# A change to a kernel

A Trainium2 kernel in raw Bass. Each change is traced through the code before it is run; then its result is given, and at the end why.

## The inputs

From the reference program:

~~~python
kernel_name = 'mk_vit_tower_d1_tok_img256_r4_03af98'
~~~

The reference program's inputs, by name, type and shape:

~~~text
x: float32 [4, 1, 1024, 64]
L0_tok_d_gamma_batched: float32 [1024, 1024]
L0_tok_Wq: float32 [64, 64]
L0_tok_bq: float32 [64]
L0_tok_Wk: float32 [64, 64]
L0_tok_bk: float32 [64]
L0_tok_Wv: float32 [64, 64]
L0_tok_bv: float32 [64]
L0_tok_Wo: float32 [64, 64]
L0_tok_bo: float32 [64]
L0_tok_prelu_a: float32 []
L0_attn_qkv_w: float32 [64, 192]
L0_attn_qkv_b: float32 [192]
L0_attn_proj_w: float32 [64, 64]
L0_attn_proj_b: float32 [64]
L0_attn_rpb_table: float32 [127, 8]
L0_ffn_gamma: float32 [64]
L0_ffn_beta: float32 [64]
L0_ffn_Wr: float32 [64, 8]
L0_ffn_br: float32 [8]
L0_ffn_W1: float32 [8, 64, 128]
L0_ffn_b1: float32 [8, 128]
L0_ffn_W2: float32 [8, 128, 64]
L0_ffn_b2: float32 [8, 64]
~~~

## The kernel

This version passes the check below. Parts that the changes do not touch are left out, as marked.

~~~python
import math
import numpy as np
import concourse.bass as bass
from concourse import mybir
from contextlib import ExitStack
def vit_tower_kernel(nc, x_t, gamma_t, tok_pack, aug_pack, up_pack, wide_pack, b2_rows, rpb_rev, out):
    fp32 = mybir.dt.float32
    bf16 = mybir.dt.bfloat16
    ALU = mybir.AluOpType
    ACT = mybir.ActivationFunctionType
    AX = mybir.AxisListType.X
    P = 128
    D, N_ALL = x_t.shape
    T = gamma_t.shape[0]
    B = N_ALL // T
    NT = T // P
    HALF = T // 2
# ... lines 18 to 20 left out
    PARTS = 3
    E = b2_rows.shape[0] // PARTS
    HID = wide_pack.shape[0]
    TERMS = 6
    ROWS = TERMS * DH
    UPPER = P // 2
    MAXROWS = ROWS + PARTS
    RING = 4
    VC = 32
# ... lines 30 to 36 left out
    UNITS = B * E
    PHASES = (slice(0, 1), slice(1, B - 1), slice(B - 1, B))
# ... lines 39 to 48 left out
    with ctx:
        def sb(name, shape, dt):
            return ctx.enter_context(nc.sbuf_tensor(name, shape, dt))
        def sem(name):
            return ctx.enter_context(nc.semaphore(name))
# ... lines 54 to 56 left out
        DC = D + 1
# ... lines 58 to 69 left out
        qk_bias = sb("qk_bias", [P, 1], fp32)
        av_b = sb("av_b", [D, P], fp32)
# ... lines 72 to 75 left out
        w2_s = wide_w[:, 0:E * D].rearrange("p (e d) -> p e d", e=E)
        bo_b = wide_w[:, E * D:E * D + D]
        alpha = wide_w[:, E * D + D:E * D + D + 1]
# ... lines 79 to 92 left out
        ident = sb("ident", [P, P], fp32)
# ... lines 94 to 96 left out
        rank = sb("rank", [P, B * NT, E], fp32)
        ones_done = sb("ones_done", [P, 1], fp32)
        zeros = sb("zeros", [P, NT], fp32)
        half_pow = sb("half_pow", [P, NT], fp32)
# ... lines 101 to 107 stand in the diff
        h_all = sb("h_all", [P, B * NT, D], fp32)
        xc = sb("xc", [P, 2, NT, D], fp32)
        sq = sb("sq", [P, NT, D], fp32)
        hn = sb("hn", [P, 2, NT, D], fp32)
# ... lines 112 to 116 left out
        hn_t = sb("hn_t", [P, HALF], fp32)
        qk_h = sb("qk_h", [P, T], bf16)
        qk_rest = sb("qk_rest", [P, T], fp32)
        qk_m = sb("qk_m", [P, T], bf16)
        qk_l = sb("qk_l", [P, T], bf16)
        v_pad = sb("v_pad", [P, NH, NT, VC], fp32)
        q_ring = sb("q_ring", [P, RING, T], bf16)
        k_ring = sb("k_ring", [P, RING, T], bf16)
        x_ring = sb("x_ring", [P, RING, PARTS, P], bf16)
        v_ring = sb("v_ring", [P, RING, NT, VC], fp32)
        probs = sb("probs", [P, 4, T], fp32)
        nmax = sb("nmax", [P, 2, NT], fp32)
        max_rest = sb("max_rest", [P, 2, NT], fp32)
        SQ = VC
# ... lines 131 to 136 left out
        ao_all = sb("ao_all", [P, B, HALF], fp32)
        xf = gamma_sb[:, 0:2, :].rearrange("p a t -> p (a t)").rearrange("p (b n) -> p b n", b=B)
        wt = gamma_sb[:, 3, :].bitcast(bf16).rearrange("p (b n) -> p b n", b=B)
        ye_t = gamma_sb[:, 4, 0:HALF]
# ... lines 141 to 157 left out
        hid = probs[:, 0:2, :]
        hid_w = probs[:, 2:4, :]
        out_s = (y_s, neg_s)
        ps = ctx.enter_context(nc.psum_tensor("ps", [P, 8, 512], fp32))
        tok_w_loaded = sem("tok_w_loaded")
        wide_loaded = sem("wide_loaded")
# ... lines 164 to 178 left out
        tables_ready = sem("tables_ready")
# ... lines 180 to 187 left out
        v_projected = sem("v_projected")
        v_copied = sem("v_copied")
        tok_scored = sem("tok_scored")
        tok_gated = sem("tok_gated")
# ... lines 192 to 198 stand in the diff
        var_ready = sem("var_ready")
        vare_ready = sem("vare_ready")
        rstd_ready = sem("rstd_ready")
        hn_ready = sem("hn_ready")
# ... lines 203 to 207 left out
        bias_turned = sem("bias_turned")
        bias_copied = sem("bias_copied")
# ... lines 210 to 213 left out
        v_pad_ready = sem("v_pad_ready")
# ... lines 215 to 254 left out
        hid_scaled = sem("hid_scaled")
        down_done = sem("down_done")
        ye_copied = sem("ye_copied")
# ... lines 258 to 262 left out
        y_seq = sem("y_seq")
# ... lines 264 to 273 left out
        def v_tile(s):
            return 2 * (s % (NT // 2)) + s // (NT // 2)
# ... lines 276 to 283 left out
        def _(sp):
# ... lines 285 to 287 left out
            def load_x(b):
                for j in range(2):
                    first = T * b + HALF * j
# ... lines 291 to 299 left out
            sp.dma_start(wide_w[:, :], wide_pack).then_inc(wide_loaded, 16)
# ... lines 301 to 313 left out
            def load_operands(g, u):
                for j in range(2):
                    rows = slice(UPPER * j, UPPER * j + ROWS)
# ... lines 317 to 359 left out
            for b in range(B):
                def store_parts(i, parts):
                    for qk, terms in enumerate((Q_TERMS, K_TERMS)):
                        to = qk_scratch[qk, NH * b:NH * (b + 1), :, terms[i], :].rearrange("h d c t -> (h d) c t")
                        sp.dma_start(to, parts[D * qk:D * qk + D, :].rearrange("r (c t) -> r c t", c=1).to_broadcast(
                            [D, to.shape[1], T])).then_inc(qk_stored[i], 16)
# ... lines 366 to 369 left out
                def store_values():
                    sp.wait_ge(v_pad_ready, b + 1)
# ... lines 372 to 429 left out
            for b in range(B):
                halves = 2 if b == B - 1 else 1
                rows = NT // halves
                for i in range(halves):
                    sp.wait_ge(out_ready, b + 1 + i)
                    cols = slice(NT // 2 // halves * i, NT // 2 // halves * (i + 1))
                    for j in range(2):
                        first = NT * b + NT // 2 * j
# ... lines 438 to 443 left out
        def _(pool):
# ... lines 445 to 454 left out
            ones_where(ident[:, :], 0, [[-1, P]], 1).then_inc(ident_ready, 1)
# ... lines 456 to 474 left out
            pool.wait_ge(wide_loaded, 16)
            pool.wait_ge(ident_ready, 1)
            gp.tensor_scalar(proj_diag[:, :], ident[0:D, 0:D], proj_b[0:D, :], None, ALU.mult).then_inc(diag_ready, 1)
            pool.wait_ge(tables_ready, 1)
# ... lines 479 to 484 left out
            def low_part(n):
                pool.wait_ge(qk_r_ready, n + 1)
                pool.wait_ge(qk_m_ready, n + 1)
                pool.wait_ge(qk_stored[2], n * 2 * 16)
                gp.tensor_tensor(qk_l[:, :], qk_rest[:, :], qk_m[:, :], ALU.subtract).then_inc(qk_l_ready, 1)
            def bias_residual(b):
# ... lines 491 to 493 left out
                gp.tensor_tensor(h_b, h_b, proj_bb[:, :].rearrange("p (m d) -> p m d", m=1).to_broadcast([P, NT, D]),
                                 ALU.add).then_inc(h_biased, 1)
# ... lines 496 to 522 left out
            def scale_attention(b):
                pool.wait_ge(ao_loaded[b], 4 * 16)
                gp.tensor_tensor(ao_all[:, b, :], ao_all[:, b, :], inv_all[:, b, :], ALU.mult).then_inc(ao_scaled, 1)
            def square_late(b):
# ... lines 527 to 529 left out
                gp.tensor_tensor(sq[:, :, :], xc[:, n % 2, :, :], xc[:, n % 2, :, :], ALU.mult).then_inc(sq_ready, 1)
# ... lines 531 to 546 left out
        def _(act):
            A = nc.scalar
            def square(n):
                act.wait_ge(xc_ready, n + 1)
                act.wait_ge(var_ready, n)
                A.activation(sq[:, :, :], xc[:, n % 2, :, :], ACT.Square).then_inc(sq_ready, 1)
            def flat(a, b, rows=P):
                return ps[0:rows, a:b, :].rearrange("p a n -> p (a n)")
            def leave_k(b):
                act.wait_ge(k_projected, b + 1)
                if b >= 2:
                    act.wait_ge(tok_scored, (b - 1) * NT)
                A.activation(k_t[:, b % 2, :], flat(5, 7), ACT.Identity, bias=kq_b).then_inc(k_copied, 1)
# ... lines 560 to 566 stand in the diff
                A.activation(hn_t[:, :], ps[:, turn_bank(n), :], ACT.Copy).then_inc(hn_t_copied, 1)
            def high_part(n):
                act.wait_ge(qk_done, n + 1)
                act.wait_ge(bias_copied, 2)
                act.wait_ge(qk_stored[0], n * 2 * 16)
                A.activation(qk_h[:, :], flat(5, 7), ACT.Identity, bias=qk_bias[:, 0:1]).then_inc(qk_h_ready, 1)
            def middle_part(n):
                act.wait_ge(qk_r_ready, n + 1)
                act.wait_ge(qk_stored[1], n * 2 * 16)
                A.activation(qk_m[:, :], qk_rest[:, :], ACT.Copy).then_inc(qk_m_ready, 1)
            def leave_vv(n):
                act.wait_ge(vv_done, n + 1)
                act.wait_ge(v_stored, n * 16)
                for j in range(2):
                    last = A.activation(
                        v_pad[:, :, NT // 2 * j:NT // 2 * (j + 1), 0:DH].rearrange("p h m c -> p m h c"),
                        ps[:, 5, :].rearrange("p (m j h c) -> p j m h c", j=2, h=NH, c=DH)[:, j], ACT.Copy)
                last.then_inc(v_pad_ready, 1)
            act.wait_ge(folded, 1)
            act.wait_ge(zeros_ready, 1)
            A.activation(w_fold[:, :], ps[:, 3, 0:P + 2 * DC + 1], ACT.Copy).then_inc(folded_copied, 1)
            for j in range(2):
                rows = slice(D * j, D * (j + 1))
                A.activation(wvo_d[rows, DC * j:DC * (j + 1)], ps[rows, 3, P:P + DC], ACT.Copy).then_inc(wvo_ready, 1)
            leave_k(0)
# ... lines 592 to 600 stand in the diff
                        A.activation(qkv_vd[rows, rows], qkv_w[rows, 2 * D:3 * D], ACT.Copy).then_inc(vd_ready, 1)
                        A.activation(proj_d[rows, rows], proj_s[rows, :], ACT.Copy).then_inc(proj_d_ready, 1)
                    act.wait_ge(up_loaded, 16)
                    for j in range(2):
                        rows = slice(UPPER * j, UPPER * (j + 1))
                        A.activation(wr_d[rows, E * j:E * (j + 1)], up_w[rows, UPS:UPS + E], ACT.Copy).then_inc(wr_ready, 1)
# ... lines 607 to 623 stand in the diff
            square(B - 1)
            middle_part(B - 2)
            leave_vv(B - 2)
            leave_hn(B - 1)
            high_part(B - 1)
            middle_part(B - 1)
            leave_vv(B - 1)
            def output_copy(it, g, u):
# ... lines 632 to 634 left out
                A.activation(o_t[:, v % 2, :], ps[:, PVB, 0:2 * P], ACT.Copy).then_inc(o_copied[v], 1)
            def attend_act(it, first, last):
                for u in range(RING):
                    g = it * RING + u
                    for s in range(NT):
                        for j in range(2):
# ... lines 641 to 643 left out
                            A.activation(probs[:, s % 4, HALF * j:HALF * (j + 1)], ps[:, key_bank(s, j), :],
                                         ACT.Exp).then_inc(exp_done[j], 1)
                        if s == 1 and not (first and u == 0):
                            output_copy(it, g, u)
                        if last and (u, s) == (RING - 1, NT - 3):
                            act.wait_ge(gap_ready, 1)
                            A.activation(e_gap[:, TILES[0]], gap[:, TILES[0]], ACT.Exp).then_inc(e_gap_ready, 1)
# ... lines 651 to 653 left out
            def gelu(k):
                act.wait_ge(up_done, k + 1)
                if k >= 2:
                    act.wait_ge(hid_scaled, k - 1)
                bank, e = up_bank(k), k % E
                A.activation(hid[:, k % 2, :], ps[:, bank:bank + 2, :].rearrange("p a n -> p (a n)"),
                             ACT.Gelu, bias=b1_s[:, e:e + 1]).then_inc(gelu_done, 1)
            def leave_ye(b):
                act.wait_ge(down_done, E * (b + 1))
                act.wait_ge(ffn_done, b)
                if b < B - 1:
                    A.activation(ye_t, ps[:, 6, :], ACT.Copy).then_inc(ye_copied, 1)
                    return
                for i in range(2):
                    cols = slice(HALF // 2 * i, HALF // 2 * (i + 1))
                    A.activation(ye_t[:, cols], ps[:, 6, cols], ACT.Copy).then_inc(ye_copied, 1)
            def norm_copy(b):
                act.wait_ge(xn_turned, b + 1)
                A.activation(xf[:, b, :], ps[:, 7, :], ACT.Identity, scale=gam_c, bias=bet_c).then_inc(xf_ready, 1)
            def weights_copy(h):
                batches = PHASES[h]
                n = batches.stop - batches.start
                act.wait_ge(w_turned, h + 1)
                A.activation(wt[:, batches, :].rearrange("p b n -> p (b n)"), ps[:, 7, :].bitcast(bf16)[:, 0:n * HALF],
                             ACT.Copy).then_inc(w_t_copied, n)
# ... lines 679 to 685 left out
            for k in range(1, UNITS):
# ... lines 687 to 694 left out
        def _(dve):
# ... lines 696 to 706 left out
            V.tensor_copy(bv_b[:, 0, :], bv_c[0:D, :].to_broadcast([D, P])).then_inc(bv_spread, 1)
            V.tensor_copy(bv_b[:, 1, :], bk_c[0:D, :].to_broadcast([D, P])).then_inc(bv_spread, 1)
            V.memset(half_pow[:, :], -0.5)
            V.memset(zeros[:, :], 0.0)
            V.memset(qk_scale[0:D, :], SCALE)
            V.memset(qk_scale[D:P, :], 1.0).then_inc(tables_ready, 1)
# ... lines 713 to 715 left out
            def bias_high():
                dve.wait_ge(aug_loaded, 3 * 16)
                V.tensor_scalar(qkv_w[:, 0:D], qkv_w[:, 0:D], SCALE, None, ALU.mult).then_inc(qk_scaled, 1)
# ... lines 719 to 727 left out
            def b2_parts(j):
                rows = slice(UPPER * j, UPPER * j + PARTS * E)
                p0, p1, p2 = (b2_p[rows, i, j, :] for i in range(PARTS))
                step(V.tensor_copy(p0, b2_r[rows, :]))
                step(V.tensor_tensor(b2_rest[rows, :], b2_r[rows, :], p0, ALU.subtract))
                step(V.tensor_copy(p1, b2_rest[rows, :]))
                V.tensor_tensor(p2, b2_rest[rows, :], p1, ALU.subtract).then_inc(b2_ready, 1)
            def over_d(m):
                return m.rearrange("p (m o) -> p m o", o=1).to_broadcast([P, NT, D])
            def norm_center(src, n):
                par = n % 2
                step = chain(norm_seq, 2 * n)
                step(V.tensor_reduce(mean[:, par, :], src, AX, ALU.add))
                step(V.tensor_scalar(nmean[:, par, :], mean[:, par, :], -1.0 / D, None, ALU.mult))
                V.tensor_tensor(xc[:, par, :, :], src, over_d(nmean[:, par, :]), ALU.add).then_inc(xc_ready, 1)
            def norm_var(n):
                par = n % 2
                dve.wait_ge(sq_ready, n + 1)
                V.tensor_reduce(var[:, par, :], sq[:, :, :], AX, ALU.add).then_inc(var_ready, 1)
                dve.wait_ge(var_ready, n + 1)
                V.tensor_scalar(vare[:, par, :], var[:, par, :], 1.0 / D if n < B else (1.0 + EPS) / D,
                                EPS if n < B else EPS * EPS, ALU.mult, ALU.add).then_inc(vare_ready, 1)
            def norm_scale(n):
# ... lines 751 to 753 left out
                V.tensor_tensor(hn[:, par, :, :].rearrange("p (c j) d -> p j c d", j=2),
                                xc[:, par, :, :].rearrange("p (j c) d -> p j c d", j=2),
                                rstd[:, par, :].rearrange("p (j c o) -> p j c o", j=2, o=1
                                                          ).to_broadcast([P, 2, NT // 2, D]),
                                ALU.mult).then_inc(hn_ready, 1)
# ... lines 759 to 763 left out
            def turn_maxima(n, par, sent):
                dve.wait_ge(max_split, n + 1)
                if sent is not None:
                    for j in range(2):
                        dve.wait_ge(max_rows[sent[0]][j], sent[1])
                V.transpose(max_t[:, par, :], max_p[:, par, :]).then_inc(max_turned[par], 1)
            def gate(b, s):
                at = b * NT + s
# ... lines 772 to 781 stand in the diff
            def leave_v(b):
                dve.wait_ge(v_projected, b + 1)
                if b == 0:
                    dve.wait_ge(folded_copied, 1)
                if b >= 2:
                    dve.wait_ge(tok_summed, (b - 1) * NT)
                V.tensor_tensor(v_s[:, b % 2, :, :].rearrange("p (a i) d -> p a i d", a=2),
                                ps[:, v_bank(b):v_bank(b) + 2, 0:DC * NT // 2].rearrange("p a (i d) -> p a i d", d=DC),
                                vo_b.rearrange("p (a c d) -> p a c d", a=1, c=1).to_broadcast([P, 2, NT // 2, DC]),
                                ALU.add).then_inc(v_copied, 1)
            def activate(n):
                h_n = h_all[:, NT * n:NT * (n + 1), :]
# ... lines 794 to 808 stand in the diff
            def rest_part(n):
                dve.wait_ge(qk_h_ready, n + 1)
                dve.wait_ge(qk_l_ready, n)
                V.scalar_tensor_tensor(out=qk_rest[:, :], in0=ps[:, 5:7, :].rearrange("p a n -> p (a n)"),
                                       scalar=qk_bias[:, 0:1], in1=qk_h[:, :], op0=ALU.add,
                                       op1=ALU.subtract).then_inc(qk_r_ready, 1)
            def low_part(n):
                dve.wait_ge(qk_r_ready, n + 1)
                dve.wait_ge(qk_m_ready, n + 1)
                dve.wait_ge(qk_stored[2], n * 2 * 16)
                V.tensor_tensor(qk_l[:, :], qk_rest[:, :], qk_m[:, :], ALU.subtract).then_inc(qk_l_ready, 1)
            leave_v(0)
# ... lines 821 to 850 stand in the diff
            first_maxima(1, 2)
            activate(B - 1)
            first_center(B - 1)
            first_maxima(2, 3)
            norm_var(B - 1)
            rest_part(B - 2)
# ... lines 857 to 859 left out
            rest_part(B - 1)
# ... lines 861 to 866 left out
            def add_residual(b):
# ... lines 868 to 871 left out
                V.tensor_tensor(h_v, h_v, ps[:, proj_bank(b), :].rearrange("p (c j d) -> p c j d", j=2, d=D),
                                ALU.add).then_inc(res_seq, 1)
# ... lines 874 to 878 left out
            def scale(b):
                norm_scale(B + b)
            def norm_affine(b):
                dve.wait_ge(xn_turned, b + 1)
                V.tensor_scalar(xf[:, b, :], ps[:, 1, :], gam_c, bet_c, ALU.mult, ALU.add).then_inc(xf_ready, 1)
            def attend_dve(it, first, last):
                for u in range(RING):
                    g = it * RING + u
                    for s in range(NT):
# ... lines 888 to 891 left out
                        if s == 0 and not (last and u == RING - 1):
                            turn_maxima(g + 1, (u + 1) % 2, None if first and u == 0 else
# ... lines 894 to 915 left out
            def logits_bias(b):
                dve.wait_ge(routed, b + 1)
                V.tensor_tensor(lg[:, NT * b:NT * (b + 1), :],
                                ps[:, 7 if b == B - 1 else 0, D * b:D * (b + 1)].rearrange("p (m e) -> p m e", e=E),
                                br_b.rearrange("p (o e) -> p o e", o=1).to_broadcast([P, NT, E]), ALU.add).then_inc(lg_read, 1)
# ... lines 921 to 931 left out
            def two_weights(h):
                dve.wait_ge(e_gap_ready, h + 1)
                step(V.tensor_scalar(tiles(den, h), tiles(e_gap, h), 1.0, None, ALU.add))
                step(V.reciprocal(tiles(w_top1, h), tiles(den, h)))
                step(V.tensor_tensor(tiles(w_top2, h), tiles(w_top1, h), tiles(e_gap, h), ALU.mult))
            def all_weights(h):
                step(V.tensor_tensor(tiles_e(hot1, h), tiles_e(hot1, h), over_e(w_top1, h), ALU.mult))
                step(V.tensor_tensor(tiles_e(hot2, h), tiles_e(hot2, h), over_e(w_top2, h), ALU.mult))
                step(V.tensor_tensor(tiles_e(w_full, h), tiles_e(hot1, h), tiles_e(hot2, h), ALU.add))
# ... lines 941 to 948 left out
            def weights_copy(b):
                dve.wait_ge(w_turned, 1)
                V.tensor_copy(wt[:, b, :], ps[:, 1, :].bitcast(bf16)[:, 0:HALF]).then_inc(w_t_copied, 1)
            for stage, arg in ((add_residual, 0), (center, 0), (add_residual, 1), (variance, 0), (center, 1),
                               (scale, 0), (add_residual, 2), (variance, 1), (norm_affine, 0), (center, 2),
                               (scale, 1), (logits_bias, 0), (variance, 2), (norm_affine, 1), (first_choice, 0),
                               (scale, 2), (logits_bias, 1), (second_top, 0), (norm_affine, 2), (second_choice, 0),
# ... lines 956 to 958 left out
            def residual(b, half):
                whole = b < B - 1
                cols = slice(0, NT // 2) if whole else slice(NT // 4 * half, NT // 4 * (half + 1))
# ... lines 962 to 965 left out
                ye_v = ps[:, bank, P * cols.start:P * cols.stop].rearrange("p (c j d) -> p j c d", j=2, d=D)
                h_v, out_h = (m.rearrange("p (j c) d -> p j c d", j=2)[:, :, cols, :]
                              for m in (h_all[:, NT * b:NT * (b + 1), :], out_s[b % 2][:, :, :]))
                V.tensor_tensor(out_h, ye_v, h_v, ALU.add).then_inc(out_ready, 1)
            WITHIN = {0: [(second_top, 1)], 1: [(second_choice, 1)], 2: [(invert_sums, B - 1)], 4: [(two_weights, 1)], 5: [(all_weights, 1)],
                      6: [(route_parts, 1)], E: [(add_residual, B - 1), (center, B - 1)], E + 1: [(variance, B - 1)],
                      E + 2: [(scale, B - 1)], E + 6: [(logits_bias, B - 1), (first_choice, 2)],
                      E + 7: [(second_top, 2), (second_choice, 2)], 2 * E + 1: [(two_weights, 2), (all_weights, 2)],
                      2 * E + 2: [(route_parts, 2)]}
            for k in range(UNITS):
                dve.wait_ge(gelu_done, k + 1)
# ... lines 977 to 984 stand in the diff
                    residual(k // E - 1, 0)
            for half in range(2):
                residual(B - 1, half)
        @block.tensor
        def _(pe):
            mm = nc.tensor.matmul
            def turn_four(dst_bank, src, done):
                for c in range(NT // 2):
                    last = nc.tensor.transpose(ps[:, dst_bank, P * c:P * (c + 1)], src[:, P * c:P * (c + 1)],
                                               ident[:, :])
                last.then_inc(done, 1)
            def turn(src, bank, done):
                for m in range(NT):
                    c = m % (NT // 2)
                    last = nc.tensor.transpose(ps[0:D, bank + m // (NT // 2), P * c:P * (c + 1)], src(m), ident[:, :])
                last.then_inc(done, 1)
            def warm(times):
                zero = sq[:, :, :].rearrange("p m d -> p (m d)")
                for _ in range(times):
                    mm(ps[:, 4, 0:P], zero[:, 0:P], zero[:, 0:P], start=True, stop=True)
# ... lines 1005 to 1008 left out
            for j in range(2):
                to = ps[D * j:D * (j + 1), 3, :]
                for i in range(2):
                    mm(to[:, D * i:D * (i + 1)], wk_t[0:D, :], wq_t[0:D, :], start=True, stop=True)
                mm(to[:, P:P + D], wv_t[0:D, :], wo_s, start=True, stop=True)
                mm(to[:, P + D:P + DC], wk_t[0:D, :], bq_c[0:D, :], start=True, stop=True)
            for i in range(2):
                mm(ps[D * i:D * (i + 1), 3, P + 2 * DC:P + 2 * DC + 1], wq_t[0:D, :], bk_c[0:D, :], start=True, stop=True)
            mm(ps[:, 3, P + DC:P + DC + D], bv_b[:, 0, :], wo_s, start=True, stop=True)
            mm(ps[:, 3, P + DC + D:P + 2 * DC], bv_b[:, 1, :], bq_c[0:D, :], start=True, stop=True).then_inc(folded, 1)
            def x_half(b, j):
# ... lines 1020 to 1027 stand in the diff
                    last = mm(ps[:, 5 + j, :], wkq_d[D * j:D * (j + 1), :], x_half(b, j), start=True, stop=True)
                last.then_inc(k_projected, 1)
            def project_v(b):
                if b:
                    pe.wait_ge(k_copied, b + 1)
                else:
                    pe.wait_ge(wvo_ready, 2)
                for c in range(NT // 2):
                    first = 2 * DC * (c % 2)
                    last = mm(ps[:, v_bank(b) + c // 2, first:first + 2 * DC], x_rows[:, HALF * b + P * c:HALF * b + P * (c + 1)],
                              wvo_d[:, :], start=True, stop=True)
                last.then_inc(v_projected, 1)
            warm(WARM[1])
            pe.wait_ge(folded_copied, 1)
            project_k(0)
            project_v(0)
            warm(WARM[2])
            def score(at):
                b, s = at // NT, at % NT
                if s == 0:
                    pe.wait_ge(k_copied, b + 1)
                if at == 1:
                    pe.wait_ge(v_copied, 1)
                if at >= 2:
                    pe.wait_ge(tok_gated, at - 1)
                for j in range(2):
                    rows = slice(D * j, D * (j + 1))
                    last = mm(ps[:, 2 * (s % 2) + j, :], k_t[rows, b % 2, P * s:P * (s + 1)], x_half(b, j),
                              start=True, stop=True)
                last.then_inc(tok_scored, 1)
            def retain(at):
                b, s = at // NT, at % NT
                if s == 0:
                    pe.wait_ge(v_copied, b + 1)
# ... lines 1062 to 1082 stand in the diff
                                               hn[:, n % 2, 2 * c:2 * c + 2, :].rearrange("p m d -> p (m d)"),
                                               ident[:, :])
                last.then_inc(hn_turned, 1)
            def project_qk(n):
# ... lines 1087 to 1093 stand in the diff
                    last = mm(ps[:, 5 + j, :], qkv_w[rows, 0:2 * D], hn_t[rows, :], start=True, stop=True)
                last.then_inc(qk_done, 1)
            def project_vv(n):
                pe.wait_ge(qk_r_ready, n + 1)
                if n == 0:
                    pe.wait_ge(vd_ready, 2)
                for c in range(NT // 2):
                    last = mm(ps[:, 5, P * c:P * (c + 1)], hn_t[:, P * c:P * (c + 1)], qkv_vd[:, :], start=True, stop=True)
                last.then_inc(vv_done, 1)
            def turn_bias():
                pe.wait_ge(aug_loaded, 3 * 16)
                pe.wait_ge(pads_ready, 1)
                mm(ps[:, 7, 0:1], qkv_b[:, 0:2 * D], ones_f[0:1, 0:1], start=True, stop=True)
                mm(ps[0:D, 7, P:2 * P], qkv_b[:, 2 * D:3 * D], ones_f[0:1, :], start=True, stop=True
                   ).then_inc(bias_turned, 1)
            def spread_bias():
                pe.wait_ge(bias_copied, 2)
                pe.wait_ge(diag_ready, 1)
                mm(ps[:, 7, 2 * P:2 * P + D], ones_f[:, :], proj_diag[:, :], start=True, stop=False)
                mm(ps[:, 7, 2 * P:2 * P + D], av_b[:, :], proj_s[0:D, :], start=False, stop=True).then_inc(bias_spread, 1)
            def scores_by_query(g, s, u, j):
                bank = S1A + 2 * (s % 2)
                rows = slice(UPPER * j, UPPER * j + ROWS)
                return mm(ps[:, bank + j, :], q_ring[rows, u, P * s:P * (s + 1)],
                          k_ring[rows, u, HALF * j:HALF * (j + 1)], start=True, stop=(s > 0 or j == 0))
# ... lines 1119 to 1121 left out
            def scores_lower(g, s, u):
                bank = S1A + 2 * (s % 2)
                last = scores_by_query(g, s, u, 0)
                if s == 0:
                    for i in range(PARTS):
                        last = mm(ps[:, bank + 1, HALF - P:HALF], flip_b[:, :], x_ring[:, u, i, :],
                                  start=False, stop=(i == PARTS - 1))
                last.then_inc(s1_ready, 1)
            def first_scores(a, z):
                for i in range(a, z):
                    if i == 0:
                        pe.wait_ge(consts_ready, 1)
                    if i < 2:
                        pe.wait_ge(tok_gated, B * NT - 1 + i)
                    if i % NT == 0:
# ... lines 1137 to 1168 stand in the diff
            first_scores(1, 2)
            turn_y(B - 1)
            turn_hn(B - 2)
            first_scores(2, 3)
            project_qk(B - 2)
            keep_busy(8)
            first_scores(3, 4)
            keep_busy(6)
            project_vv(B - 2)
            first_scores(4, 5)
            keep_busy(2)
            turn_hn(B - 1)
            first_scores(5, 6)
            keep_busy(1)
            project_qk(B - 1)
            first_scores(6, 7)
            keep_busy(5)
            project_vv(B - 1)
            for i in range(7, 2 * NT):
                first_scores(i, i + 1)
                keep_busy(3 if i < 2 * NT - 2 else 0)
            pe.wait_ge(qk_r_ready, B)
            pe.wait_ge(v_pad_ready, B)
            def scores_by_key(s, u, j):
                corner = s == NT - 1 and j == 0
                rows = slice(UPPER * j, UPPER * j + MAXROWS)
                last = mm(ps[:, key_bank(s, j), :], k_ring[rows, u, P * s:P * (s + 1)],
                          q_ring[rows, u, HALF * j:HALF * (j + 1)], start=True, stop=not corner)
                if corner:
                    for i in range(PARTS):
                        last = mm(ps[:, key_bank(s, j), 0:P], x_ring[:, u, i, :], flip_b[:, :], start=False,
                                  stop=(i == PARTS - 1))
                last.then_inc(s2_ready, 1)
            def values(it, g, m, u):
# ... lines 1203 to 1206 left out
                for j in range(4):
                    last = mm(ps[VC * j:VC * (j + 1), PVB, 0:2 * P], v_ring[:, u, m, :],
# ... lines 1209 to 1238 left out
            def logits(b):
# ... lines 1240 to 1243 left out
                for c in range(NT // 2):
                    first = D * b + 2 * E * c
# ... lines 1246 to 1248 left out
            def turn_weights(h):
# ... lines 1250 to 1254 left out
                for b in range(PHASES[h].start, PHASES[h].stop):
                    for c in range(NT // 2):
                        first = HALF * (b - PHASES[h].start) + P * c
# ... lines 1258 to 1260 left out
            def up(k):
# ... lines 1262 to 1271 left out
                for j in range(2):
                    rows = slice(UPPER * j, UPPER * (j + 1))
# ... lines 1274 to 1282 left out
            def attend_pe(it, first, last):
                for u in range(RING):
                    g = it * RING + u
                    ahead = not (last and u >= RING - 2)
# ... lines 1287 to 1295 left out
                    for s in range(NT):
# ... lines 1297 to 1313 left out
                        if ahead:
# ... lines 1315 to 1325 left out
            def spread(k):
                b, e = k // E, k % E
                if k:
                    pe.wait_ge(hid_scaled, k)
                if e == 0:
                    pe.wait_ge(w_t_copied, b + 1)
                for j in range(2):
                    rows = slice(UPPER * j, UPPER * (j + 1))
                    last = mm(ps[:, 4 + j, :], pick[rows, e, :], wt[rows, b, :], start=True, stop=True)
                last.then_inc(spread_done, 1)
            def down(k):
                b, e = k // E, k % E
                pe.wait_ge(hid_scaled, k + 1)
                if e == 0:
                    pe.wait_ge(ye_copied, b)
# ... lines 1341 to 1349 stand in the diff
                    pe.wait_ge(res_seq, B)
                if b == 1:
                    pe.wait_ge(lg_read, B)
                if b == 2:
                    pe.wait_ge(w_t_copied, B)
# ... lines 1355 to 1357 left out
                if b < B - 1:
                    turn_four(7, ye_t, ffn_done)
                    return
                for half in range(2):
                    pe.wait_ge(ye_copied, b + 1 + half)
                    for c in range(NT // 4 * half, NT // 4 * (half + 1)):
                        last = nc.tensor.transpose(ps[:, 0 if half else 7, P * c:P * (c + 1)], ye_t[:, P * c:P * (c + 1)],
                                                   ident[:, :])
# ... lines 1366 to 1373 left out
            for k in range(UNITS):
                if k + 1 < UNITS:
# ... lines 1376 to 1382 left out
            down(UNITS - 1)
# ... lines 1384 to 1425 left out
~~~

## The check

Each version is built for the chip and then run in the instruction-level simulator with its race detector on. The run must end, and the outputs must be finite and agree with the reference within bounds. A version can fail by a data race, a semaphore race, a deadlock, NaN or inf, wrong values, a read of memory that it has not written, or a refusal by the build. The simulator fills memory that was never written with NaN and refuses most reads of bytes that still belong to an earlier tile. The race detector takes semaphore waits and drains, with what follows from them, as order. Queue order serves between TensorE's matmuls and transposes, except in the row-tile case below; on another engine it does not order a compute instruction's write after an earlier compute instruction's read, whatever the distance. It also counts as data races, when nothing orders them, two engines on one PSUM bank and 32-partition quadrant, reads included; two matmuls from different row tiles of one tiling mode into one bank and quadrant; and two Pool instructions in which different Q7 cores both read or both write the same 16 partitions, the cores being counted from each operand's start partition. A wait on an engine's compute instruction covers its earlier compute instructions. Most reads of SBUF or PSUM bytes last written under another tensor's name are refused, padding included.

## Change 1, to the kernel above

~~~diff
--- before.py
+++ after.py
@@ -101,7 +101,8 @@
         qk_scale = sb("qk_scale", [P, 1], fp32)
         k_t = sb("k_t", [P, 2, T], fp32)
         v_s = sb("v_s", [P, 2, NT, DC], fp32)
-        gated = sb("gated", [P, 2, T], fp32)
+        gated = sb("gated", [P, 3, T], fp32)
+        bo_c = sb("bo_c", [P, VC], fp32)
         ret_t = sb("ret_t", [P, HALF], fp32)
         y_s = sb("y_s", [P, NT, D], fp32)
         neg_s = sb("neg_s", [P, NT, D], fp32)
@@ -192,7 +193,7 @@
         tok_summed = sem("tok_summed")
         ret_copied = sem("ret_copied")
         y_turned = sem("y_turned")
-        y_read = sem("y_read")
+        bo_turned = sem("bo_turned")
         h_ready = sem("h_ready")
         xc_ready = sem("xc_ready")
         sq_ready = sem("sq_ready")
@@ -560,7 +561,9 @@
             def leave_ret(n):
                 act.wait_ge(tok_summed, (n + 1) * NT)
                 act.wait_ge(y_turned, n)
-                A.activation(ret_t[:, :], ps[:, 4, :], ACT.Copy).then_inc(ret_copied, 1)
+                if n == 0:
+                    act.wait_ge(bo_turned, P // VC)
+                A.activation(ret_t[:, :], ps[:, 4, :], ACT.Identity, bias=bo_c[:, 0:1]).then_inc(ret_copied, 1)
             def leave_hn(n):
                 act.wait_ge(hn_turned, n + 1)
                 act.wait_ge(vv_done, n)
@@ -592,9 +595,19 @@
             for b in range(B):
                 if b >= 1:
                     leave_ret(b - 1)
+                if b >= 3:
+                    leave_vv(b - 3)
                 if b == 1:
                     act.wait_ge(bias_spread, 1)
                     A.activation(proj_bb[:, :], ps[:, 7, 2 * P:2 * P + D], ACT.Copy).then_inc(bias_kept, 1)
+                if b + 1 < B:
+                    leave_k(b + 1)
+                if b == 0:
+                    act.wait_ge(bias_turned, 1)
+                    act.wait_ge(tables_ready, 1)
+                    A.activation(qk_bias[:, :], ps[:, 7, 0:1], ACT.Identity, scale=qk_scale[:, 0:1]).then_inc(bias_copied, 1)
+                    A.activation(av_b[:, :], ps[0:D, 7, P:2 * P], ACT.Copy).then_inc(bias_copied, 1)
+                if b == 1:
                     act.wait_ge(pads_ready, 1)
                     for j in range(2):
                         rows = slice(D * j, D * (j + 1))
@@ -607,17 +620,11 @@
                 if b >= 2:
                     leave_hn(b - 2)
                     high_part(b - 2)
-                    middle_part(b - 2)
-                    leave_vv(b - 2)
-                if b + 1 < B:
-                    leave_k(b + 1)
-                if b == 0:
-                    act.wait_ge(bias_turned, 1)
-                    act.wait_ge(tables_ready, 1)
-                    A.activation(qk_bias[:, :], ps[:, 7, 0:1], ACT.Identity, scale=qk_scale[:, 0:1]).then_inc(bias_copied, 1)
-                    A.activation(av_b[:, :], ps[0:D, 7, P:2 * P], ACT.Copy).then_inc(bias_copied, 1)
                 if b >= 1:
                     square(b - 1)
+                if b >= 2:
+                    middle_part(b - 2)
+            leave_vv(B - 3)
             leave_ret(B - 1)
             leave_hn(B - 2)
             high_part(B - 2)
@@ -772,10 +779,10 @@
                 if b == 0 and s % 2 == 0:
                     dve.wait_ge(gamma_loaded[s // 2], 16)
                 dve.wait_ge(tok_scored, at + 1)
-                if at >= 2:
-                    dve.wait_ge(tok_summed, at - 1)
+                if at >= 3:
+                    dve.wait_ge(tok_summed, at - 2)
                 dve.wait_ge(v_copied, b + 1)
-                V.scalar_tensor_tensor(out=gated[:, s % 2, :],
+                V.scalar_tensor_tensor(out=gated[:, at % 3, :],
                                        in0=ps[:, 2 * (s % 2):2 * (s % 2) + 2, :].rearrange("p a n -> p (a n)"),
                                        scalar=v_s[:, b % 2, v_tile(s), D:DC], in1=gamma_sb[:, s, :], op0=ALU.add,
                                        op1=ALU.mult).then_inc(tok_gated, 1)
@@ -794,15 +801,16 @@
                 dve.wait_ge(y_turned, n + 1)
                 if n == 0:
                     dve.wait_ge(wide_loaded, 16)
-                bo_m = bo_b.rearrange("p (a b d) -> p a b d", a=1, b=1).to_broadcast([P, NT // 2, 2, D])
-                V.tensor_tensor(y_s[:, :, :].rearrange("p (j c) d -> p c j d", j=2),
-                                ps[:, 7, :].rearrange("p (c j d) -> p c j d", j=2, d=D), bo_m,
-                                ALU.add).then_inc(y_read, 1)
-                dve.wait_ge(y_read, n + 1)
-                V.tensor_scalar(neg_s[:, :, :], y_s[:, :, :], 0.0, alpha, ALU.min, ALU.mult).then_inc(y_seq, 1)
+                y_v = ps[:, 7, :].rearrange("p (m d) -> p m d", d=D)
+                V.tensor_scalar(neg_s[:, :, :], y_v, 0.0, alpha, ALU.min, ALU.mult).then_inc(y_seq, 1)
                 dve.wait_ge(y_seq, n + 1)
-                V.scalar_tensor_tensor(out=h_n, in0=y_s[:, :, :], scalar=0.0, in1=neg_s[:, :, :],
+                V.scalar_tensor_tensor(out=h_n, in0=y_v, scalar=0.0, in1=neg_s[:, :, :],
                                        op0=ALU.max, op1=ALU.add).then_inc(h_ready, 1)
+            def turn_bo():
+                dve.wait_ge(wide_loaded, 16)
+                for i in range(P // VC):
+                    rows, first = slice(VC * i, VC * (i + 1)), VC * i % D
+                    V.transpose(bo_c[rows, :], bo_b[rows, first:first + VC]).then_inc(bo_turned, 1)
             def first_center(n):
                 dve.wait_ge(h_ready, n + 1)
                 norm_center(h_all[:, NT * n:NT * (n + 1), :], n)
@@ -821,30 +829,36 @@
             for b in range(B):
                 for s in range(NT):
                     gate(b, s)
-                    if b == 0 and s == 5:
+                    if b == 0 and s == 6:
+                        leave_v(1)
+                        turn_bo()
+                    if b == 0 and s == 7:
                         bias_high()
-                    if b == 0 and s == 6:
+                    if b == 1 and s == 0:
                         bias_middle()
-                    if b == 1 and s == 0:
+                    if b == 1 and s == 1:
                         bias_low()
-                    if b == 1 and s in (1, 2):
-                        b2_parts(s - 1)
-                    if b >= 2 and s == 3:
-                        rest_part(b - 2)
+                    if b == 1 and s in (2, 3):
+                        b2_parts(s - 2)
+                    if b == B - 1 and s == 0:
+                        low_part(0)
                     if b >= 1 and s == 4:
                         activate(b - 1)
+                        if b + 1 < B:
+                            leave_v(b + 1)
+                    if b == B - 1 and s == 5:
+                        rest_part(1)
                     if b >= 1 and s == 5:
                         first_center(b - 1)
                     if b >= 1 and s == 6:
                         norm_var(b - 1)
-                    if b >= 2 and s == 6:
-                        low_part(b - 2)
+                    if b == B - 2 and s == NT - 1:
+                        rest_part(0)
                     if b == B - 1 and s == NT - 1:
                         row_max(0, 0, 0)
+                        low_part(1)
                     if b >= 1 and s == NT - 1:
                         norm_scale(b - 1)
-                    if b + 1 < B and s == NT - 1:
-                        leave_v(b + 1)
             def first_maxima(a, z):
                 for i in range(a, z):
                     row_max(i // NT, i % NT, i // NT)
@@ -977,8 +991,12 @@
                 dve.wait_ge(spread_done, k + 1)
                 if k >= 2:
                     dve.wait_ge(down_done, k - 1)
-                V.tensor_tensor(hid_w[:, k % 2, :], hid[:, k % 2, :],
-                                ps[:, 4:6, :].rearrange("p a n -> p (a n)"), ALU.mult).then_inc(hid_scaled, 1)
+                pieces = 2 if k == UNITS - 1 else 1
+                for i in range(pieces):
+                    cols = slice(HALF // pieces * i, HALF // pieces * (i + 1))
+                    V.tensor_tensor(hid_w[:, k % 2, :].rearrange("p (j n) -> p j n", j=2)[:, :, cols],
+                                    hid[:, k % 2, :].rearrange("p (j n) -> p j n", j=2)[:, :, cols],
+                                    ps[:, 4:6, cols], ALU.mult).then_inc(hid_scaled, 1)
                 for stage, arg in WITHIN.get(k, []):
                     stage(arg)
                 if k > E and k % E == 2:
@@ -1020,8 +1038,6 @@
                 return x_rows[D * j:D * (j + 1), HALF * b:HALF * (b + 1)]
             def project_k(b):
                 pe.wait_ge(x_loaded[b], 2 * 16)
-                if b >= 2:
-                    pe.wait_ge(v_pad_ready, b - 2)
                 if b >= 1:
                     pe.wait_ge(v_copied, b)
                 for j in range(2):
@@ -1062,21 +1078,24 @@
                     pe.wait_ge(ret_copied, b)
                 pe.wait_ge(tok_gated, at + 1)
                 for j in range(2):
-                    last = mm(ps[D * j:D * (j + 1), 4, :], v_s[:, b % 2, v_tile(s), 0:D], gated[:, s % 2, HALF * j:HALF * (j + 1)],
+                    last = mm(ps[D * j:D * (j + 1), 4, :], v_s[:, b % 2, v_tile(s), 0:D], gated[:, at % 3, HALF * j:HALF * (j + 1)],
                               start=(s == 0), stop=(s == NT - 1))
                 last.then_inc(tok_summed, 1)
             def turn_y(n):
                 pe.wait_ge(ret_copied, n + 1)
                 if n == 0:
                     pe.wait_ge(bias_kept, 1)
-                pe.wait_ge(y_read, n)
-                turn_four(7, ret_t, y_turned)
+                pe.wait_ge(h_ready, n)
+                for c in range(NT // 2):
+                    last = nc.tensor.transpose(ps[:, 7, :].rearrange("p (j c d) -> p c j d", j=2, d=D)[:, c],
+                                               ret_t[:, P * c:P * (c + 1)], ident[:, :])
+                last.then_inc(y_turned, 1)
             def turn_hn(n):
                 pe.wait_ge(hn_ready, n + 1)
                 if n == B - 1:
-                    pe.wait_ge(y_read, B)
+                    pe.wait_ge(h_ready, B)
                 else:
-                    pe.wait_ge(v_copied, min(n + 3, B))
+                    pe.wait_ge(v_copied, B)
                     pe.wait_ge(v_pad_ready, n)
                 for c in range(NT // 2):
                     last = nc.tensor.transpose(ps[:, turn_bank(n), P * c:P * (c + 1)],
@@ -1087,7 +1106,7 @@
                 if n == 0:
                     pe.wait_ge(qk_scaled, 1)
                 pe.wait_ge(hn_t_copied, n + 1)
-                pe.wait_ge(v_copied, min(n + 3, B))
+                pe.wait_ge(v_copied, B)
                 pe.wait_ge(v_pad_ready, n)
                 for j in range(2):
                     rows = slice(D * j, D * (j + 1))
@@ -1137,32 +1156,35 @@
                         pe.wait_ge(operands[i // NT], 16 * N_OPERANDS)
                     scores_upper(i // NT, i % NT, i // NT)
                     scores_lower(i // NT, i % NT, i // NT)
-            for at in range(2):
-                score(at)
-            for b in range(B):
-                for s in range(NT):
-                    at = b * NT + s
+            for ahead, behind in ((0, None), (1, 0), (2, 1), (3, None), (4, None)):
+                score(ahead)
+                if behind is not None:
+                    retain(behind)
+            for i in range(1, B * NT // 2):
+                b, p = i // (NT // 2), i % (NT // 2)
+                for at in (2 * i, 2 * i + 1):
                     retain(at)
-                    if at + 2 < B * NT:
-                        score(at + 2)
-                    if b >= 2 and s == 0:
-                        turn_hn(b - 2)
-                    if b >= 2 and s == 1:
-                        project_qk(b - 2)
-                    if b >= 1 and s == 2:
-                        turn_y(b - 1)
-                    if b >= 2 and s == 3:
-                        project_vv(b - 2)
-                    if b + 1 < B and s == 4:
-                        project_k(b + 1)
-                    if b + 1 < B and s == 6:
-                        project_v(b + 1)
-                    if b == 0 and s == 6:
-                        turn_bias()
-                    if b == 0 and s == 7:
-                        spread_bias()
-                    if b == B - 1 and s == 6:
-                        first_scores(0, 1)
+                if b + 1 < B and p == (0 if b else 1):
+                    project_k(b + 1)
+                if b >= 2 and p == (1 if b == B - 1 else 2):
+                    project_qk(b - 2)
+                if b == 0 and p == 3:
+                    turn_bias()
+                for at in (2 * i + 3, 2 * i + 4):
+                    if at < B * NT:
+                        score(at)
+                if b >= 1 and p == 0:
+                    turn_y(b - 1)
+                if b + 1 < B and p == (0 if b else 1):
+                    project_v(b + 1)
+                if b >= 2 and p == (0 if b == B - 1 else 1):
+                    turn_hn(b - 2)
+                if b >= 2 and p == (2 if b == B - 1 else 3):
+                    project_vv(b - 2)
+                if b == 0 and p == 3:
+                    spread_bias()
+                if i == B * NT // 2 - 2:
+                    first_scores(0, 1)
             def keep_busy(times):
                 for _ in range(times):
                     mm(ps[:, 4, :], flip_b[:, :], k_ring[:, 0, 0:HALF], start=True, stop=True)
@@ -1341,9 +1363,14 @@
                     for i in range(PARTS):
                         mm(ps[:, 6, :], b2_p[:, i, :, :].rearrange("p j d -> p (j d)"), wt[:, b, :],
                            start=(i == 0), stop=False)
-                for j in range(2):
-                    last = mm(ps[D * j:D * (j + 1), 6, :], w2_s[:, e, :], hid_w[:, k % 2, HALF * j:HALF * (j + 1)],
-                              start=False, stop=(e == E - 1))
+                pieces = 2 if k == UNITS - 1 else 1
+                for i in range(pieces):
+                    cols = slice(HALF // pieces * i, HALF // pieces * (i + 1))
+                    pe.wait_ge(hid_scaled, k + 1 + i)
+                    for j in range(2):
+                        last = mm(ps[D * j:D * (j + 1), 6, cols], w2_s[:, e, :],
+                                  hid_w[:, k % 2, HALF * j + cols.start:HALF * j + cols.stop],
+                                  start=False, stop=(e == E - 1 and i == pieces - 1))
                 last.then_inc(down_done, 1)
             def finish(b):
                 if b == 0:
~~~

### Trace

**Step 1. The hunks, in order.**
- `gated` goes from 2 to 3 slots (+4096 B per partition); `bo_c` [P, 32] fp32 is new (+128 B).
- `y_read` is replaced by `bo_turned`.
- `leave_ret` adds bias `bo_c[:, 0:1]`: bank 4 to `ret_t`.
- ACT loop reordered: `leave_vv`, `leave_k`, bias copies, `square`, `middle_part`; `leave_vv(B - 3)` follows the loop.
- `gate` uses slot `at % 3` and waits `tok_summed >= at - 2`.
- `activate` reads bank 7 twice and no longer writes `y_s`; `turn_bo` is new.
- DVE loop placements move.
- The last `hid_w` multiply is split into two pieces, with one more `hid_scaled` increment.
- `project_k` loses `v_pad_ready`.
- `retain` uses `at % 3`; `turn_y` writes bank 7 strided and waits `h_ready`; `turn_hn` and `project_qk` wait `v_copied` B.
- PE loop goes in pairs; `down` is split for the last unit.

**Step 2. Shapes.** `xf` holds B·HALF in 2T columns, so B = 4. The bank-7 view `(c j d)` with `j=2` gives 512 = 8·64, so D = 64, NT = 8, T = 1024, HALF = 512.

**Step 3. Is the bias the right vector?** `V.transpose(bo_c[rows, :], bo_b[rows, first:first + VC])` runs with rows 0, 32, 64, 96 and first 0, 32, 0, 32. The old code used `bo_b` on every partition without a partition broadcast, so its rows are equal. Thus `bo_c[p, 0]` = bo[p % 64], which matches `ps[D * j:D * (j + 1), 4, :]`. Four increments meet `act.wait_ge(bo_turned, P // VC)`. Each 32×32 block stays in its own quadrant, and `wide_loaded` precedes the read.

**Step 4. Column order of y.** `"p (j c d) -> p c j d"`, slice c, puts (j, d) at column 256j + 64c + d, that is m = 4j + c. The old `y_s` view `(j c) d` had the same m. Elements are fp32, so the 2-byte pair rule for PE transposes is not involved.

**Step 5. `activate` hazards.** `tensor_scalar` and `scalar_tensor_tensor` have one PSUM input each. `dve.wait_ge(y_seq, n + 1)` orders the read of `neg_s`. Does activate(n+1) overwrite `neg_s` under the earlier read? `first_center(n)` waits `h_ready` n + 1 between them. Bank 7 is rewritten by `turn_y(n)` after `h_ready >= n`, which covers both reads; `turn_hn(3)` waits `h_ready` 4. For n = 0, `bias_kept` covers ACT's last read of bank 7.

**Step 6. `gated` ring.** Gate 3 writes slot 0 after `tok_summed >= 1`, so retain 0 is finished. Gate 31 (slot 1) waits 29, that is retain 28, whose slot is 28 % 3 = 1. Both sides index by `at % 3`.

**Step 7. PE order by hand.** Prologue: s0, s1, r0, s2, r1, s3, s4. Then i=1: r2 r3, k(1), s5 s6, v(1). i=2: r4 r5, s7 s8. i=3: r6 r7, turn_bias, s9 s10, spread_bias. i=4: r8 r9, k(2), s11 s12, turn_y(0), v(2). i=8: r16 r17, k(3), s19 s20, turn_y(1), v(3). i=9: r18 r19, s21 s22, turn_hn(0). i=10: r20 r21, qk(0), s23 s24. i=11: r22 r23, s25 s26, vv(0). i=12: r24 r25, s27 s28, turn_y(2), turn_hn(1). i=13: r26 r27, qk(1), s29 s30. i=14: r28 r29, s31, vv(1), first_scores(0). i=15: r30 r31. All 32 scores and retains occur once.

**Step 8. Can this order lock up early?** s4 needs gate 2, which needs no `tok_summed`. s8 needs gate 6 and `k_copied` 2; gate 6 precedes `leave_v(1)`, and its `tok_summed` 4 comes from r3. `leave_v(1)` needs v(1) at i=1, which needs `leave_k(1)`, the first ACT work of b = 0. `spread_bias` needs `bias_copied` 2, next on ACT. At i=4, v(2) needs `leave_k(2)`, after `leave_ret(0)` (r7, `bo_turned` after gate 6) and `bias_spread` (i=3). `activate(0)` follows gate 12, which needs s12 at i=4; turn_y(0) and v(2) come without waiting for it.

**Step 9. Middle trip.** k(3) needs `v_copied` 3, after gate 12. turn_hn(0) needs `v_copied` 4; `leave_v(3)` follows gate 20 (s20, i=8) and `activate(1)` (turn_y(1), i=8). `norm_var(1)` after gate 22 needs `square(1)`, behind `high_part(0)`; qk(0) at i=10 needs only r21, so gate 21. `rest_part(0)` after gate 23 gives `qk_r_ready` 1; vv(0) follows s26, which needs gate 24 past it. `low_part(0)` after gate 24 needs `middle_part(0)`, behind `square(1)`, whose `xc_ready` 2 follows gate 21.

**Step 10. Last trip.** `leave_ret(2)` needs r23; `leave_vv(0)` needs vv(0) at i=11; turn_hn(1) needs that `v_pad_ready` 1. `rest_part(1)` after gate 29 needs `high_part(1)`, hence qk(1) at i=13. `square(2)` needs `first_center(2)` right behind it. vv(1) needs `qk_r_ready` 2. first_scores(0) waits `tok_gated` 31 and `operands[0]`; on DVE, `row_max(0, 0, 0)` now precedes `low_part(1)`. Does loading operands 0 depend on batch 1's low part? Batch 0's parts come from `low_part(0)` and `leave_vv(0)`, which are earlier. The SP order of those loads is left out, so this stays a risk without a shown cycle.

**Step 11. Banks 5 and 6 after the removed wait.** `project_k` lost `v_pad_ready` b − 2. The first vv is at i=11, after k(3) at i=8, so nothing remains to guard. Sequence: v(3), read by `leave_v(3)`; turn_hn(0) after `v_copied` 4; qk(0) after `hn_t_copied`; vv(0) after `qk_r_ready` 1, which follows `qk_h_ready`; turn_hn(1) after `v_pad_ready` 1. Each PSUM reader on another engine is awaited, as the Trainium skill's PSUM page requires by bank and quadrant.

**Step 12. Reused SBUF.** `leave_v(3)` waits `tok_summed` 16, covering gates 8–15 through their retains. `high_part(1)` rewrites `qk_h`; ACT's `middle_part(0)` waited `qk_r_ready` 1. `rest_part(1)` waits `qk_l_ready` 1. `leave_hn(1)` waits `vv_done` 1. `first_center(2)` rewrites `xc[0]`, read by `norm_scale(0)`: DVE waited `qk_h_ready` 1 in `rest_part(0)`, which follows qk(0), turn_hn(0) and `hn_ready` 1. The same chain frees `hn[0]` for `norm_scale(2)`.

**Step 13. Split last unit.** Piece 0 covers columns 0–255 of both j halves, piece 1 columns 256–511. `down` waits `hid_scaled` 16·E-style counts k + 1, then k + 2, and DVE supplies exactly two. `down_done` still rises once. Does `stop` only on piece 1 leave columns open? `scores_lower` closes a bank by a 128-column matmul after a full one with `stop=False`. On the chip `last_mm` has no observable effect (the Trainium skill's PSUM page). No later `spread` writes banks 4 and 5 here.

**Step 14. Space and names.** Growth is 4224 B per partition; the total cannot be formed. No printed `y_read` remains. `y_s` is next written by `residual` under the same name.

**Step 15. Weighing.** No printed line gives a fault. The riskiest access is the second read of bank 7 in `activate`, closed by `pe.wait_ge(h_ready, n)`; the residual risk is unseen SP load order and SBUF space. The forecast is a pass.

Verdict before the run: it passes the check (chance of passing: 82 in 100).

### Result

The version passed the check. It also gave the right result on a Trainium2 chip.

## Why change 1 passed

A near version failed with a data race:

~~~text
PsumBankConflict: PSUM bank conflict (core 0): Activation READ(ps) and the earlier PE WRITE(ps) both use PSUM bank 6, partitions 0-31, and nothing orders them: the earlier instruction is PE instruction #2797 and engine Activation is only synchronized with PE instructions through #2796.
Prior Instruction I-5082 :  PE Matmult wait:S[hid_scaled]>=33 out=[dt.float32@ps_set+3328:[[4096, 64], [1, 256]]] in=[dt.float32@probs_set+3328:[[4096, 128], [1, 256]], dt.float32@wide_w_set+448:[[660, 128], [1, 64]]] start_tensor_calc=False stop_tensor_calc=True tile_size=(128, 64) tile_position=(0, 0) 
[cut]
~~~

From that version to this one:

~~~diff
--- before.py
+++ after.py
@@ -674,5 +674,4 @@
                 for i in range(2):
                     cols = slice(HALF // 2 * i, HALF // 2 * (i + 1))
-                    act.wait_ge(down_done, UNITS + i)
                     A.activation(ye_t[:, cols], ps[:, 6, cols], ACT.Copy).then_inc(ye_copied, 1)
             def norm_copy(b):
@@ -1372,6 +1371,6 @@
                         last = mm(ps[D * j:D * (j + 1), 6, cols], w2_s[:, e, :],
                                   hid_w[:, k % 2, HALF * j + cols.start:HALF * j + cols.stop],
-                                  start=False, stop=(e == E - 1))
-                    last.then_inc(down_done, 1)
+                                  start=False, stop=(e == E - 1 and i == pieces - 1))
+                last.then_inc(down_done, 1)
             def finish(b):
                 if b == 0:
~~~

The easiest place to break is the last unit's split `down`. It writes bank 6 in two 256-column pieces, and ScalarE's `leave_ye` copies bank 6 out. `act.wait_ge(down_done, E * (b + 1))` asks for 32 at b = 3. This version increments `down_done` once, after the loop over pieces (`last.then_inc(down_done, 1)`), so 32 arrives only when both pieces are written.

In the near version the increment sat inside that loop. The first piece already brought the count to 31 + 1 = 32, and the extra wait `UNITS + i` is also 32 at i = 0. The copy of columns 0–255 could then start while piece 1 wrote columns 256–511. The message shows this: the PE write waits `hid_scaled` >= 33, which is k + 1 + i with k = 31 and i = 1. It goes to ps+3328, which is 6·512 + 256, against an Activation read of bank 6. That the read is the i = 0 copy is likely; the message does not print it.

The deciding rule stands in the check's statement and in the Trainium skill's PSUM page: two engines conflict on a bank and 32-partition quadrant, even at disjoint columns. The page reports a hardware error for a TensorE write against a ScalarE read. The near version on a chip: not run.

The trace in hindsight. The forecast was right. Step 13 came nearest with "`down_done` still rises once", but it named no reader of bank 6; step 15 put the main risk in `activate` instead.

Step 13's "16·E-style counts" is false: the waits are 32, then 33. Step 9's "needs only r21" is false: `project_qk(0)` also waits `qk_scaled` 1, `hn_t_copied` 1 and `v_copied` 4.

Step 10 left the SP load order open and step 14 the space total, both on left-out lines; the pass settles them for this version. Step 11 rested partly on the unprinted `v_bank` and `turn_bank`.

To carry over. When a matmul group into one PSUM bank is split into column pieces, check that the semaphore releasing another engine's read of that bank counts the last piece, because disjoint columns of one bank and quadrant still conflict.
